# A change to a kernel

A Trainium2 kernel in raw Bass. Each change is traced through the code before it is run; then its result is given, and at the end why.

## The inputs

From the reference program:

~~~python
kernel_name = 'mk_conv_preact_d2_conv_nhwc128_r2_40e1d7'
_drawn_inputs = setup_inputs
def setup_inputs(seed: int=0):
    np.random.seed(seed)
    _w = jnp.asarray
    def _rec_inputs():
        import jax
        import jax.numpy as jnp
        _gk = jax.random.key(seed)
        x = -7.109e-05 + 0.9999 * jax.random.normal(jax.random.fold_in(_gk, 1), (16, 64, 128, 64), jnp.float32)
        return x
    x = _rec_inputs()
    def _L0_conv_setup():
        import jax, jax.numpy as jnp
        import numpy as np
        GAMMA = 4
        def _rel_indices(n):
            idx = jnp.arange(n, dtype=jnp.float32)
            d = idx[None, :] - idx[:, None]
            return jnp.stack([d, d * d], axis=-1)
        key = jax.random.key(seed)
        k1, k2, k3, k4 = jax.random.split(key, 4)
        b, w, n, c = (16, 64, 128, 64)
        x = jax.random.normal(k1, (b, w, n, c), dtype=jnp.float32)
        att_std = 0.01
        attention_centers = att_std * jax.random.normal(k2, (GAMMA, 1), dtype=jnp.float32)
        attention_spreads = 1.0 + att_std * jax.random.normal(k3, (GAMMA, 1), dtype=jnp.float32)
        token_proj_n_bias = 0.01 * jax.random.normal(k4, (1, n, 1), dtype=jnp.float32)
        return {'x': x, 'attention_centers': attention_centers, 'attention_spreads': attention_spreads, 'token_proj_n_bias': token_proj_n_bias}
    _L0_conv_all = _L0_conv_setup()
    _L0_conv_in = {k: v for k, v in _L0_conv_all.items() if k in ('attention_centers', 'attention_spreads', 'token_proj_n_bias')}
    del _L0_conv_all
    def _L1_conv_setup():
        import jax, jax.numpy as jnp
        import numpy as np
        B, H, W_DIM, C = (8, 64, 128, 64)
        K = 9
        def conv1d_same(y, W):
            return jax.lax.conv_general_dilated(y, W, window_strides=(1,), padding='SAME', dimension_numbers=('NWC', 'WIO', 'NWC'))
        key = jax.random.key(seed)
        kx, kw = jax.random.split(key)
        x = jax.random.normal(kx, (B, H, W_DIM, C), dtype=jnp.float32)
        W = jax.random.normal(kw, (K, C, C), dtype=jnp.float32) * 0.02
        return {'x': x, 'W': W}
    _L1_conv_all = _L1_conv_setup()
    _L1_conv_in = {k: v for k, v in _L1_conv_all.items() if k in ('W',)}
    del _L1_conv_all
    return {'x': x, 'L0_conv_attention_centers': _L0_conv_in['attention_centers'], 'L0_conv_attention_spreads': _L0_conv_in['attention_spreads'], 'L0_conv_token_proj_n_bias': _L0_conv_in['token_proj_n_bias'], 'L1_conv_W': _L1_conv_in['W']}
def setup_inputs(seed=0):
    import zlib
    import numpy as np
    out = dict(_drawn_inputs(seed))
    spreads = {}
    factors = {'L0_conv_attention_centers': 8.0,
     'L0_conv_attention_spreads': 8.0,
     'L0_conv_token_proj_n_bias': 7.959}
    for name, (base, spread) in spreads.items():
        noise = np.random.default_rng([zlib.crc32(name.encode()), seed]).standard_normal(out[name].shape)
        drawn = base * np.exp(spread * noise) if base else spread * noise
        out[name] = jnp.asarray(drawn.astype(out[name].dtype))
    for name, factor in factors.items():
        out[name] = (out[name] * factor).astype(out[name].dtype)
    return out
~~~

## The kernel

This version passes the check below. Parts that the changes do not touch are left out, as marked.

~~~python
import concourse.bass as bass
from concourse import mybir
from contextlib import ExitStack
def mix_and_scan_kernel(nc: bass.Bass, x: bass.AP, centers: bass.AP, spreads: bass.AP,
                        token_bias: bass.AP, conv_w: bass.AP, out: bass.AP):
    f32 = mybir.dt.float32
    f32r = mybir.dt.float32r
    i32 = mybir.dt.int32
    ALU = mybir.AluOpType
    ACT = mybir.ActivationFunctionType
    AX = mybir.AxisListType
    B, H, N, C = x.shape
    S = centers.shape[0]
    V = C // S
    K = conv_w.shape[0]
    PAD = (K - 1) // 2
    P = 128
    J = N // 2
    G = 32
    CG = C // G
    EPS = 1e-5
    D = PAD + 1
    EDGE = PAD // 2
    W = B // 2
    NS = 2
    WS = W // NS
    SW = WS * J
    STEPS = 8
    ITERS = H // STEPS
    CH = 4
    CR = H // CH
    CC = CR * C
    HR = CR // 2
    RG = 2
    GROUPS = STEPS // RG
    TU = 2 * CH
    HALF_COUNT = H // 2 * CG
    x_nat = x.rearrange("b h n c -> n b h c")
    out_pairs = out.rearrange("b h (j q) c -> b h j (q c)", q=2)
    with ExitStack() as ctx:
        def sb(name, shape, dt=f32):
            return ctx.enter_context(nc.sbuf_tensor(name, shape, dt))
        def pb(name):
            return ctx.enter_context(nc.psum_tensor(name, [P, 512], f32))
        def sem(name):
            return ctx.enter_context(nc.semaphore(name))
        x1_paired = sb("x1_paired", [P, H * W * J])
        rows = sb("rows", [P, 2, RG, W, J])
        x_sb = sb("x_sb", [P, 2, H * C])
        xs = sb("xs", [P, 2, CC])
        wh = sb("wh", [P, D, P], f32r)
        wl = sb("wl", [P, D, P], f32r)
        mix = sb("mix", [P, S, P])
        JP = J + 2 * EDGE
# ... lines 55 to 70 left out
        rstd1_c = sb("rstd1_c", [P, 2, G, CG])
# ... lines 72 to 81 left out
        bias_col = sb("bias_col", [P, 1])
# ... lines 83 to 86 left out
        w_raw = x1_paired[:, 0:D * P].rearrange("p (d m) -> p d m", d=D)
        at = D * P
        def scratch(n):
            nonlocal at
            at += n
            return x1_paired[:, at - n:at]
# ... lines 93 to 99 left out
        att_row = scratch(2 * S)
# ... lines 101 to 114 left out
        var1_ps = ps_small[:, G:2 * G]
        shift1_ps = ps_small[:, 64:65]
        mean2 = ps_small[:, 66:67]
        var2_ps = ps_small[:, 68:69]
        w_loaded = sem("w_loaded")
        small_loaded = sem("small_loaded")
        w_zeroed = sem("w_zeroed")
        w_high = sem("w_high")
        setup_dve = sem("setup_dve")
        consts = sem("consts")
        pool_chain = sem("pool_chain")
        pool_consts = sem("pool_consts")
        proj_ps = sem("proj_ps")
# ... lines 128 to 131 left out
        setup_done = sem("setup_done")
# ... lines 133 to 145 left out
        rstd1_c_ready = sem("rstd1_c_ready")
        mean_rstd_ready = sem("mean_rstd_ready")
        shift1_in_ps = sem("shift1_in_ps")
        shift1_ready = sem("shift1_ready")
        xs_ready = sem("xs_ready")
# ... lines 151 to 161 left out
        var2_ready = sem("var2_ready")
        rstd2_ready = sem("rstd2_ready")
        shift2_ready = sem("shift2_ready")
# ... lines 165 to 173 left out
        def x1_unit(wave, b, c, u):
            if wave == 1:
                v = x1_paired[:, bass.ds(b * (H * J) + (c * CR + u * HR) * J, HR * J)]
                return v.rearrange("p (h j) -> p h j", j=J)
            v = x1_paired[:, :].rearrange("p (h w j) -> p h w j", w=W, j=J)
            v = v[:, c * CR + u * HR:c * CR + (u + 1) * HR, bass.ds(b, 1), :]
            return v.rearrange("p h w j -> p h (w j)")
        def x1_rows(wave, it, row, n, b0, nb):
            if wave == 0:
                v = x1_paired[:, bass.ds(it * (STEPS * W * J) + row * W * J, n * W * J)]
                return v.rearrange("p (h w j) -> p h w j", h=n, w=W)[:, :, b0:b0 + nb, :]
            v = x1_paired[:, :].rearrange("p (w h j) -> p h w j", w=W, j=J)
            return v[:, bass.ds(it * STEPS + row, n), b0:b0 + nb, :]
        def alone(eng, done):
            eng.wait_ge(done, 1)
        def held(eng, n):
            return n if isinstance(n, int) else eng.to_reg(n)
        def is_zero(n):
            return isinstance(n, int) and n == 0
        def is_last(it):
            return isinstance(it, int) and it == ITERS - 1
        block = ctx.enter_context(nc.Block())
        @block.sync
        def _(sp):
            def load_chunk(b, e, c):
                if not (isinstance(b, int) and b < 2):
                    turned = held(sp, TU * b - 2 * TU + 2 * c + 2)
                    alone(sp, w_zeroed)
                    sp.wait_ge(in_turned, turned)
                sp.dma_start(x_sb[:, e, c * CC:(c + 1) * CC].rearrange("n (h c) -> n h c", c=C),
                             x_nat[:, bass.ds(b, 1), c * CR:(c + 1) * CR, :].rearrange("n b h c -> n (b h) c")
                             ).then_inc(x_loaded[e][c], 16)
            for c in range(CH):
                load_chunk(0, 0, c)
            sp.wait_ge(w_zeroed, 1)
            for q in range(2):
                for o in range(2):
                    ds = [d for d in range(D) if 0 <= 2 * d + q - o < K]
                    k0 = 2 * ds[0] + q - o
                    sp.dma_start(w_raw[q * C:(q + 1) * C, ds[0]:ds[-1] + 1, o * C:(o + 1) * C],
                                 conv_w[k0:k0 + 2 * len(ds) - 1:2, :, :].rearrange("k c o -> c k o")
                                 ).then_inc(w_loaded, 16)
            for c in range(CH):
                load_chunk(1, 1, c)
            with sp.Fori(1, W // 2) as pair:
                for e in range(2):
                    for c in range(CH):
                        load_chunk(2 * pair + e, e, c)
            for n in range(CH + 2):
                load_chunk(W + n // CH, n // CH, n % CH)
            def store_row(wave, h, t, buf):
                staged_rows = held(sp, t)
                alone(sp, w_zeroed)
                sp.wait_ge(out_staged, staged_rows)
                src = staged[:, buf, :].rearrange("p (m f) -> p m f", f=P)
                for e in range(2):
                    dst = out_pairs[wave * W + e:(wave + 1) * W:2, bass.ds(h, 1), :, :]
                    sp.dma_start(dst.rearrange("m h j f -> (h j) m f"),
                                 src[e * J:(e + 1) * J, :, :]).then_inc(stored[buf], 16)
            def iteration(wave, it, b, e, more):
                for i in range(STEPS):
                    if not (is_zero(it) and i == 0):
                        store_row(wave, it * STEPS + i - 1, (it + wave * ITERS) * STEPS + i, (i + 1) % 2)
                    if i in (0, 2) and more >= 1:
                        load_chunk(b + 1, 1 - e, 2 + i // 2)
                    if i in (4, 6) and more >= 2:
                        load_chunk(b + 2, e, (i - 4) // 2)
            for e in range(2):
                iteration(0, e, W + e, e, 2)
            with sp.Fori(1, ITERS // 2 - 1) as pair:
                for e in range(2):
                    iteration(0, 2 * pair + e, 2 * pair + (W + e), e, 2)
            for e in range(2):
                iteration(0, ITERS - 2 + e, B - 2 + e, e, 1 - e)
            store_row(0, H - 1, H, 1)
            iteration(1, 0, None, None, 0)
            with sp.Fori(1, ITERS) as it:
                iteration(1, it, None, None, 0)
            store_row(1, H - 1, 2 * H, 1)
            for n in range(2):
                sp.wait_ge(stored[n], 2 * H // 2 * 32)
        @block.gpsimd
        def _(pool):
            nc.gpsimd.memset(ident[:, :], 0.0).then_inc(pool_chain, 1)
            nc.gpsimd.memset(group_of, 0.0).then_inc(pool_chain, 1)
            pool.wait_ge(pool_chain, 2)
            nc.gpsimd.affine_select(out=ident[:, :], in_=ident[:, :], compare_op=ALU.not_equal, fill=1.0,
                                    base=0, pattern=[[-1, P]], channel_multiplier=1).then_inc(pool_consts, 1)
            n = 2
            for q in range(2):
                for e in range(CG):
# ... lines 265 to 267 left out
                    n += 1
                    pool.wait_ge(pool_chain, n)
            for q in range(2):
                for e in range(CG):
                    nc.gpsimd.tensor_copy(group_avg[:, q, :, e], group_of).then_inc(pool_consts, 1)
            nc.gpsimd.iota(dist_i, pattern=[[1, N]], base=0,
                           channel_multiplier=-1).then_inc(pool_consts, 1)
            def spread_rstd1(b):
                ready, read, own = held(pool, b + 1), held(pool, b), held(pool, 2 * b + 2)
                alone(pool, consts)
                pool.wait_ge(rstd1_ready, ready)
                if not is_zero(b):
                    pool.wait_ge(mean_rstd_ready, read)
                for q in range(2):
                    nc.gpsimd.tensor_copy(rstd1_c[:, q, :, :],
                                          rstd1[:, :].unsqueeze(2).to_broadcast([P, G, CG])
                                          ).then_inc(rstd1_c_ready, 1)
                pool.wait_ge(rstd1_c_ready, own)
            def scale_chunk(b, e, c):
                n = b * CH + c
                if not (isinstance(b, int) and n < 2):
                    for m in range(2):
                        pool.wait_ge(mix_done[m], n - 1)
                src = x_sb[:, e, c * CC:(c + 1) * CC].rearrange("p (h c) -> p h c", c=C)
                r = rstd1_c[:, 0, :, :].rearrange("p g e -> p (g e)").unsqueeze(1).to_broadcast([P, CR, C])
                nc.gpsimd.tensor_tensor(xs[:, c % 2, :].rearrange("p (h c) -> p h c", c=C), src, r,
                                        ALU.mult).then_inc(xs_ready, 1)
            def rstd2_of(b):
                pool.wait_ge(var2_ready, b + 1)
                nc.gpsimd.tensor_tensor(rstd2[:, bass.ds(b, 1)], var2[:, :], half_power[:, 0:1],
                                        ALU.pow).then_inc(rstd2_ready, 1)
            def prep(b, e, i, prev, more):
                if i % 2 == 1 and i < STEPS - 1:
                    scale_chunk(b, e, (i + 1) // 2)
                if i == 6 and prev:
                    rstd2_of(b - 1)
                if i == 7 and more:
                    spread_rstd1(b + 1)
                    scale_chunk(b + 1, 1 - e, 0)
            def add_carry(wave, it, i, s):
                t = (it + wave * ITERS) * STEPS + i
                pool.wait_ge(carry_ready[s], t + 1)
                if not is_zero(t):
                    pool.wait_ge(out_turned, t)
                nc.gpsimd.tensor_tensor(total[s][:, :].rearrange("p (w j) -> p w j", w=WS),
                                        x1_rows(wave, it, i, 1, s * WS, WS)[:, 0, :, :],
                                        carry[s][:, :].rearrange("p (w j) -> p w j", w=WS),
                                        ALU.add).then_inc(total_ready[s], 1)
            def iteration(wave, it, b, e, prev, more):
                for i in range(STEPS):
                    for s in range(NS):
                        add_carry(wave, it, i, s)
                    if b is not None:
                        prep(b, e, i, prev, more)
            pool.wait_ge(consts, 1)
            spread_rstd1(0)
            scale_chunk(0, 0, 0)
# ... lines 325 to 338 left out
                iteration(0, ITERS - 2 + e, B - 2 + e, e, True, e == 0)
            rstd2_of(B - 1)
            with pool.Fori(0, ITERS) as it:
                iteration(1, it, None, None, False, False)
        @block.scalar
        def _(act):
            act.dma_start(att_row[0:1, 0:S], centers.rearrange("s a -> a s")).then_inc(small_loaded, 16)
            act.dma_start(att_row[0:1, S:2 * S], spreads.rearrange("s a -> a s")).then_inc(small_loaded, 16)
            act.dma_start(bias_col[:, :], token_bias.rearrange("a n e -> n (a e)")).then_inc(small_loaded, 16)
            for s in range(S):
                act.wait_ge(score_ready, s + 1)
                nc.scalar.activation(prob[:, s, :], score[:, s, :], ACT.Exp, bias=neg_max[:, s:s + 1],
                                     accum_out=exp_sum[:, s:s + 1]).then_inc(prob_ready, 1)
            def std1_of(b):
                act.wait_ge(var1_ready, b + 1)
                nc.scalar.activation(std1[:, :], var1[:, :], ACT.Sqrt).then_inc(std1_ready, 1)
            def keep_in(b, e, wave, bw, c, u, free):
                n = b * CH + c
                act.wait_ge(shift1_ready, b + 1)
                half = held(act, 2 * n + u + 1)
                alone(act, setup_done)
                if free is not None:
                    for s in range(NS):
                        act.wait_ge(total_ready[s], free)
                act.wait_ge(in_turned, half)
                dst = x1_unit(wave, bw, c, u)
                for r in range(2):
# ... lines 366 to 370 left out
            def prep(b, e, wave, bw, i, prev, it):
                if i < 3 and prev:
                    c, u = (i + 5) // 2, (i + 5) % 2
                    keep_in(b - 1, 1 - e, wave, bw - 1, c, u, None if it is None else (it - 1) * STEPS + 2 * c + 2)
                if i >= 3:
                    c, u = (i - 3) // 2, (i - 3) % 2
                    keep_in(b, e, wave, bw, c, u, None if it is None else it * STEPS + 2 * c + 2)
            def finish(b, e, wave, bw, free):
                for n in range(5, TU):
                    keep_in(b, e, wave, bw, n // 2, n % 2, free)
            def norm_rows(wave, it, g, w):
                t = (it + wave * ITERS) * STEPS + g * RG
                if not (isinstance(t, int) and t < 2 * RG):
                    used = held(act, t - RG)
                    alone(act, setup_done)
                    for s in range(NS):
                        act.wait_ge(carry_ready[s], used)
                b = wave * W + w
                nc.scalar.activation(rows[:, g % 2, :, w, :], x1_rows(wave, it, g * RG, RG, w, 1)[:, :, 0, :],
                                     ACT.Identity, scale=rstd2[:, b:b + 1],
                                     bias=shift2[:, b:b + 1]).then_inc(rows_ready, 1)
            def stage_out(t, buf):
                act.wait_ge(out_turned, t)
                if not (isinstance(t, int) and t <= 2):
                    act.wait_ge(stored[buf], (t - 1 - buf) * 16)
                nc.scalar.activation(staged[:, buf, :], ps_out[:, :], ACT.Copy).then_inc(out_staged, 1)
            def iteration(wave, it, b, e, prev, more):
                first, last = is_zero(it), is_last(it)
                for i in range(STEPS):
                    t = (it + wave * ITERS) * STEPS + i
                    begins = first and i == 0
                    for s in range(NS):
                        if not (last and i == STEPS - 1):
                            act.wait_ge(carry_ready[s], t + 1)
                            nc.scalar.activation(carry_h[s][:, :, EDGE:EDGE + J],
                                                 carry[s][:, :].rearrange("p (w j) -> p w j", w=WS),
                                                 ACT.Copy).then_inc(high_ready[s], 1)
                        if s == 0 and not begins:
                            stage_out(t, (i + 1) % 2)
                        g = i // RG + 1
                        if not (last and g == GROUPS):
                            for k in range(2):
                                norm_rows(wave, it + g // GROUPS, g % GROUPS, (i % RG) * 2 * NS + 2 * s + k)
                        if s == 1 and i == 6 and more:
                            std1_of(b + 1)
                    if b is not None:
                        prep(b, e, 1, it, i, prev, it)
            def alone_prep(b, e, prev):
                for i in range(STEPS):
                    if i == 6:
                        std1_of(b + 1)
                    prep(b, e, 0, b, i, prev, None)
            act.wait_ge(setup_done, 1)
            std1_of(0)
            for e in range(2):
                alone_prep(e, e, e > 0)
            with act.Fori(1, W // 2) as pair:
                for e in range(2):
                    alone_prep(2 * pair + e, e, True)
            finish(W - 1, 1, 0, W - 1, None)
            act.wait_ge(shift2_ready, W)
            for w in range(W):
                norm_rows(0, 0, 0, w)
            for e in range(2):
                iteration(0, e, W + e, e, e > 0, True)
            with act.Fori(1, ITERS // 2 - 1) as pair:
                for e in range(2):
                    iteration(0, 2 * pair + e, 2 * pair + (W + e), e, True, True)
            for e in range(2):
                iteration(0, ITERS - 2 + e, B - 2 + e, e, True, e == 0)
            finish(B - 1, 1, 1, W - 1, H)
            stage_out(H, 1)
            act.wait_ge(shift2_ready, B)
            for w in range(W):
                norm_rows(1, 0, 0, w)
            iteration(1, 0, None, None, False, False)
            with act.Fori(1, ITERS - 1) as it:
                iteration(1, it, None, None, False, False)
            iteration(1, ITERS - 1, None, None, False, False)
            stage_out(2 * H, 1)
        @block.vector
        def _(dve):
            nc.vector.memset(w_raw, 0.0).then_inc(w_zeroed, 1)
            nc.vector.memset(half_power[:, :], -0.5).then_inc(consts, 1)
            nc.vector.memset(ones_row, 1.0)
            nc.vector.memset(inv256[:, :], 1.0 / (2 * P))
            nc.vector.memset(minus_avg[:, :], -1.0 / P)
            for s in range(NS):
                nc.vector.memset(carry_h[s][:, :, :].bitcast(f32), 0.0).then_inc(high_ready[s], 1)
                nc.vector.memset(carry_l[s][:, :, :].bitcast(f32), 0.0).then_inc(low_ready[s], 1)
            def stats1(b, e, half, first, count):
                for c in (2 * half, 2 * half + 1):
                    dve.wait_ge(x_loaded[e][c], 8 * (b - e) + 16)
                v = x_sb[:, e, 2 * half * CC:2 * (half + 1) * CC]
                v = v.rearrange("p (h m g e) -> p m h e g", m=G // 2, g=2, e=CG)
                for m in range(first, first + count):
                    ins = nc.vector.bn_stats(st1[:, half, 2 * m:2 * m + 2, :].rearrange("p g k -> p (g k)"),
                                             v[:, m, :, :, :])
                if half == 1 and first + count == G // 2:
                    ins.then_inc(stats1_done, 1)
            for half in range(2):
                stats1(0, 0, half, 0, G // 2)
            dve.wait_ge(small_loaded, 48)
            dve.wait_ge(pool_consts, 2 + 2 * CG)
            nc.vector.tensor_tensor(proj_row[0:1, 0:S], att_row[0:1, 0:S], att_row[0:1, S:2 * S], ALU.mult)
            nc.vector.tensor_scalar(proj_row[0:1, S:2 * S], att_row[0:1, S:2 * S], -0.5, None,
                                    ALU.mult).then_inc(setup_dve, 1)
            nc.vector.tensor_copy(dist, dist_i).then_inc(setup_dve, 1)
            dve.wait_ge(setup_dve, 2)
            nc.vector.tensor_tensor(dist2, dist, dist, ALU.mult).then_inc(setup_dve, 1)
            dve.wait_ge(proj_ps, 1)
            nc.vector.tensor_copy(proj, ps_small[:, 0:2 * S]).then_inc(setup_dve, 1)
            dve.wait_ge(setup_dve, 4)
            for s in range(S):
                nc.vector.tensor_scalar(lin[:, s, :], dist, proj[:, s:s + 1], None, ALU.mult).then_inc(setup_dve, 1)
            dve.wait_ge(setup_dve, 4 + S)
            for s in range(S):
                nc.vector.scalar_tensor_tensor(score[:, s, :], dist2, proj[:, S + s:S + s + 1], lin[:, s, :],
                                               ALU.mult, ALU.add).then_inc(setup_dve, 1)
            dve.wait_ge(setup_dve, 4 + 2 * S)
            nc.vector.reduce_max(peak, score, AX.X).then_inc(setup_dve, 1)
            dve.wait_ge(setup_dve, 5 + 2 * S)
            nc.vector.tensor_scalar(neg_max, peak, -1.0, None, ALU.mult).then_inc(score_ready, S)
            dve.wait_ge(prob_ready, S)
            nc.vector.reciprocal(inv_sum, exp_sum).then_inc(setup_dve, 1)
            dve.wait_ge(setup_dve, 6 + 2 * S)
            for s in range(S):
                nc.vector.tensor_scalar(posmap[:, s, :], prob[:, s, :], inv_sum[:, s:s + 1], None,
                                        ALU.mult).then_inc(posmap_ready, 1)
            dve.wait_ge(w_loaded, 64)
            nc.vector.tensor_copy(wh[:, :, :], w_raw).then_inc(w_high, 1)
            dve.wait_ge(w_high, 1)
            nc.vector.tensor_tensor(wl[:, :, :], w_raw, wh[:, :, :].bitcast(f32), ALU.subtract)
            dve.wait_ge(posmap_t, 1)
            turned = ps_in[0][:, :].rearrange("p (s m) -> p s m", s=S)
            nc.vector.tensor_copy(mix[:, :, :], turned).then_inc(setup_done, 1)
            def spread(row):
                return row.unsqueeze(1).unsqueeze(3).to_broadcast([P, 2, G, CG])
            def deviations1(b):
                dve.wait_ge(mean1_ps, b + 1)
                nc.vector.tensor_tensor(dev[:, :, :], st1[:, :, :, 1],
                                        mean1.unsqueeze(1).to_broadcast([P, 2, G]),
                                        ALU.subtract).then_inc(dev_ready, 1)
                dve.wait_ge(dev_ready, b + 1)
                nc.vector.tensor_tensor(dev2[:, :, :], dev[:, :, :], dev[:, :, :], ALU.mult).then_inc(dev2_ready, 1)
                dve.wait_ge(dev2_ready, b + 1)
                nc.vector.scalar_tensor_tensor(m2[:, :, :], dev2[:, :, :], float(HALF_COUNT), st1[:, :, :, 2],
                                               ALU.mult, ALU.add).then_inc(m2_ready, 1)
            def variance1(b):
                dve.wait_ge(var1_in_ps, b + 1)
                nc.vector.tensor_scalar(var1[:, :], var1_ps, 1.0 / HALF_COUNT, EPS, ALU.mult,
                                        ALU.add).then_inc(var1_ready, 1)
            def rstd1_of(b):
                dve.wait_ge(std1_ready, b + 1)
                nc.vector.reciprocal(guess1[:, :], std1[:, :]).then_inc(guess1_ready, 1)
                dve.wait_ge(guess1_ready, b + 1)
                nc.vector.scalar_tensor_tensor(square1[:, :], guess1[:, :], -0.5, guess1[:, :],
                                               ALU.mult, ALU.mult).then_inc(square1_ready, 1)
                dve.wait_ge(square1_ready, b + 1)
                nc.vector.tensor_tensor(ratio1[:, :], square1[:, :], var1[:, :], ALU.mult).then_inc(ratio1_ready, 1)
                dve.wait_ge(ratio1_ready, b + 1)
                nc.vector.scalar_tensor_tensor(rstd1[:, :], ratio1[:, :], 1.5, guess1[:, :],
                                               ALU.add, ALU.mult).then_inc(rstd1_ready, 1)
            def mean_rstd1(b):
                dve.wait_ge(rstd1_c_ready, 2 * b + 2)
                nc.vector.tensor_tensor(mean_rstd[:, :, :, :], spread(mean1), rstd1_c[:, :, :, :],
                                        ALU.mult).then_inc(mean_rstd_ready, 1)
            def keep_shift1(b, e):
                dve.wait_ge(shift1_in_ps, b + 1)
                if not (isinstance(b, int) and b < 2):
                    dve.wait_ge(in_kept, TU * b - TU)
                nc.vector.tensor_copy(shift1[:, e:e + 1], shift1_ps).then_inc(shift1_ready, 1)
            def mix_to_x1(b, e, c, m):
                dve.wait_ge(mix_done[m], b * CH + c + 1)
                v = x_sb[:, e, c * CC:(c + 1) * CC].rearrange("p (n s) -> p s n", s=S)[:, 2 * m:2 * m + 2, :]
                nc.vector.scalar_tensor_tensor(v, ps_mix[m][:, :].rearrange("p (s n) -> p s n", s=2),
                                               bias_col[:, 0:1], v, ALU.add, ALU.add).then_inc(x1_done[m], 1)
            def stats2(b, wave, bw, c, u):
                if c == 0 and u == 0 and not is_zero(b):
                    dve.wait_ge(mv_ready, b)
                dve.wait_ge(in_kept, 2 * (b * CH + c) + u + 1)
                nc.vector.bn_stats(st2[:, 2 * c + u, :], x1_unit(wave, bw, c, u)).then_inc(stats2_done, 1)
            def moments2(b):
                seen = held(dve, TU * b + TU)
                alone(dve, consts)
                dve.wait_ge(stats2_done, seen)
                nc.vector.bn_aggr(mv[:, :], st2[:, :, :].rearrange("p n k -> p (n k)")).then_inc(mv_ready, 1)
            def deviations2(b):
                dve.wait_ge(mean2_ps, b + 1)
                nc.vector.tensor_tensor(dev_c[:, :], mv[:, 0:1], mean2, ALU.subtract).then_inc(dev_c_ready, 1)
                nc.vector.tensor_copy(mean2_kept[:, :], mean2).then_inc(mean2_kept_ready, 1)
                dve.wait_ge(dev_c_ready, b + 1)
                nc.vector.scalar_tensor_tensor(var_p[:, :], dev_c[:, :], dev_c[:, 0:1], mv[:, 1:2],
                                               ALU.mult, ALU.add).then_inc(var_p_ready, 1)
            def variance2(b):
                dve.wait_ge(var2_in_ps, b + 1)
                nc.vector.tensor_scalar(var2[:, :], var2_ps, EPS, None, ALU.add).then_inc(var2_ready, 1)
            def shift2_of(b):
                dve.wait_ge(rstd2_ready, b + 1)
                dve.wait_ge(mean2_kept_ready, b + 1)
                nc.vector.scalar_tensor_tensor(shift2[:, bass.ds(b, 1)], mean2_kept[:, :], -1.0, rstd2[:, bass.ds(b, 1)],
                                               ALU.mult, ALU.mult).then_inc(shift2_ready, 1)
            def prep(b, e, wave, bw, i, gap, prev, more):
                if gap == 0 and (i > 0 or prev):
                    if i > 0:
                        mix_to_x1(b, e, (i - 1) // 2, (i - 1) % 2)
                    else:
                        mix_to_x1(b - 1, 1 - e, 3, 1)
                if i == 6 and gap == 0 and prev:
                    variance2(b - 1)
                if i == 7 and gap == 2 and prev:
                    shift2_of(b - 1)
                if i == 6 and gap == 2 and more:
                    deviations1(b + 1)
                if i == 6 and gap == 3 and more:
                    variance1(b + 1)
                if i == 7 and gap == 1 and more:
                    rstd1_of(b + 1)
                if i == 0 and gap == 0 and not is_zero(b):
                    mean_rstd1(b)
                if i == 1 and gap == 0 and not is_zero(b):
                    keep_shift1(b, e)
                if gap == 1:
                    if i >= 4:
                        stats2(b, wave, bw, (i - 4) // 2, (i - 4) % 2)
                    elif prev:
                        stats2(b - 1, wave, bw - 1, (i + 4) // 2, (i + 4) % 2)
                if i == 3 and gap == 3 and prev:
                    moments2(b - 1)
                if i == 5 and gap == 1 and prev:
                    deviations2(b - 1)
                if more and i < 4:
                    stats1(b + 1, 1 - e, 0, 4 * i + gap, 1)
                if more and 4 <= i < 6:
                    stats1(b + 1, 1 - e, 1, 8 * (i - 4) + 2 * gap, 2)
            def finish(b, e, wave, bw):
                mix_to_x1(b, e, 3, 1)
                for n in range(4, TU):
                    stats2(b, wave, bw, n // 2, n % 2)
                moments2(b)
                deviations2(b)
                variance2(b)
                shift2_of(b)
            def iteration(wave, it, b, e, prev, more):
                last = is_last(it)
                for i in range(STEPS):
                    t = (it + wave * ITERS) * STEPS + i
                    for s in range(NS):
                        dve.wait_ge(conv_done[s], t + 1)
                        if i % RG == 0:
                            dve.wait_ge(rows_ready, W // RG * t + W)
                        if not is_zero(t):
                            dve.wait_ge(total_ready[s], t)
                        nc.vector.scalar_tensor_tensor(
                            carry[s][:, :], ps_conv[s][:, 0:SW], 0.0,
                            rows[:, (i // RG) % 2, i % RG, s * WS:(s + 1) * WS, :].rearrange("p w j -> p (w j)"),
                            ALU.max, ALU.add).then_inc(carry_ready[s], 1)
                        if b is not None:
                            prep(b, e, 1, it, i, 2 * s, prev, more)
                        if not (last and i == STEPS - 1):
                            dve.wait_ge(high_ready[s], t + 2)
                            nc.vector.tensor_tensor(carry_l[s][:, :, EDGE:EDGE + J],
                                                    carry[s][:, :].rearrange("p (w j) -> p w j", w=WS),
                                                    carry_h[s][:, :, EDGE:EDGE + J].bitcast(f32),
                                                    ALU.subtract).then_inc(low_ready[s], 1)
                        if b is not None:
                            prep(b, e, 1, it, i, 2 * s + 1, prev, more)
            def alone_prep(b, e, prev):
                for i in range(STEPS):
                    for gap in range(4):
                        prep(b, e, 0, b, i, gap, prev, True)
            deviations1(0)
            variance1(0)
            rstd1_of(0)
            mean_rstd1(0)
            keep_shift1(0, 0)
            for e in range(2):
                alone_prep(e, e, e > 0)
            with dve.Fori(1, W // 2) as pair:
                for e in range(2):
                    alone_prep(2 * pair + e, e, True)
            finish(W - 1, 1, 0, W - 1)
            for e in range(2):
# ... lines 654 to 667 left out
        def _(pe):
            pe.wait_ge(setup_dve, 1)
            nc.tensor.matmul(ps_small[:, 0:2 * S], ones_row[0:1, :], proj_row[0:1, :],
                             start=True, stop=True).then_inc(proj_ps, 1)
            pe.wait_ge(posmap_ready, S)
            pe.wait_ge(pool_consts, 1)
            for s in range(S):
                ins = nc.tensor.transpose(ps_in[0][:, s * P:(s + 1) * P], posmap[:, s, :], ident[:, :])
            ins.then_inc(posmap_t, 1)
            pe.wait_ge(setup_done, 1)
            def average(ps, weights, srcs, done):
                for n, v in enumerate(srcs):
                    ins = nc.tensor.matmul(ps, weights, v, start=(n == 0), stop=(n == len(srcs) - 1))
                ins.then_inc(done, 1)
            def mix_bank(b, c, m):
                n = b * CH + c
                pe.wait_ge(xs_ready, n + 1)
                if not is_zero(n):
                    pe.wait_ge(x1_done[m], n)
                for s in (2 * m, 2 * m + 1):
                    ins = nc.tensor.matmul(ps_mix[m][:, (s % 2) * CR * V:(s % 2 + 1) * CR * V],
                                           mix[:, s, :], xs[:, c % 2, s:CC:S], start=True, stop=True)
                ins.then_inc(mix_done[m], 1)
            def turn_in(b, e, c, u):
                n = b * CH + c
                for m in range(2):
                    pe.wait_ge(x1_done[m], n + 1)
                if not is_zero(n):
                    pe.wait_ge(in_kept, 2 * n - 1 + u)
                for k in range(HR // 2):
                    at = c * CC + (u * HR + 2 * k) * C
                    ins = nc.tensor.transpose(ps_in[u][:, k * P:(k + 1) * P], x_sb[:, e, at:at + P], ident[:, :])
                ins.then_inc(in_turned, 1)
            def mean1_of(b):
                pe.wait_ge(stats1_done, b + 1)
                average(mean1, inv256[:, :], [st1[:, half, :, 1] for half in range(2)], mean1_ps)
            def var1_of(b):
                pe.wait_ge(m2_ready, b + 1)
                average(var1_ps, inv256[:, :], [m2[:, half, :] for half in range(2)], var1_in_ps)
            def shift1_of(b):
                pe.wait_ge(mean_rstd_ready, b + 1)
                average(shift1_ps, mean_rstd[:, :, :, :].rearrange("p q g e -> p (q g e)"),
                        [minus_avg[:, :]], shift1_in_ps)
            def mean2_of(b):
                pe.wait_ge(mv_ready, b + 1)
                average(mean2, group_avg[:, :, :, :].rearrange("p q g e -> p (q g e)"), [mv[:, 0:1]], mean2_ps)
            def var2_of(b):
                pe.wait_ge(var_p_ready, b + 1)
                average(var2_ps, group_avg[:, :, :, :].rearrange("p q g e -> p (q g e)"), [var_p[:, :]], var2_in_ps)
            def prep(b, e, i, after, prev, more):
                if after == 0:
                    if i == 6 and more:
                        if prev:
                            pe.wait_ge(var2_ready, b)
                        mean1_of(b + 1)
                    if i < 3 and prev:
                        turn_in(b - 1, 1 - e, (i + 5) // 2, (i + 5) % 2)
                    if i >= 3:
                        turn_in(b, e, (i - 3) // 2, (i - 3) % 2)
                else:
                    mix_bank(b, i // 2, i % 2)
                    if i == 0 and not is_zero(b):
                        shift1_of(b)
                    if i == 4 and prev:
                        mean2_of(b - 1)
                    if i == 5 and prev:
                        var2_of(b - 1)
                    if i == 6 and more:
                        var1_of(b + 1)
            def finish(b, e):
                for n in range(5, TU):
                    turn_in(b, e, n // 2, n % 2)
                mean2_of(b)
                var2_of(b)
            def turn_out(t):
                if not (isinstance(t, int) and t <= 1):
                    pe.wait_ge(out_staged, t - 1)
                for s in range(NS):
                    pe.wait_ge(total_ready[s], t)
                    for m in range(WS // 2):
                        ins = nc.tensor.transpose(ps_out[:, s * SW + m * P:s * SW + (m + 1) * P],
                                                  total[s][:, m * P:(m + 1) * P], ident[:, :])
                ins.then_inc(out_turned, 1)
            def convolve(t, s):
                pe.wait_ge(high_ready[s], t + 1)
                for w in (wh, wl):
                    for d in range(D):
                        nc.tensor.matmul(ps_conv[s][:, 0:SW], w[:, d, :], carry_h[s][:, :, d:d + J],
                                         start=(w is wh and d == 0), stop=False)
                pe.wait_ge(low_ready[s], t + 1)
                for d in range(D):
                    ins = nc.tensor.matmul(ps_conv[s][:, 0:SW], wh[:, d, :], carry_l[s][:, :, d:d + J],
                                           start=False, stop=(d == D - 1))
                ins.then_inc(conv_done[s], 1)
            def iteration(wave, it, b, e, prev, more):
                for i in range(STEPS):
                    t = (it + wave * ITERS) * STEPS + i
                    for s in range(NS):
                        convolve(t, s)
                        if s == 0 and not (i == 0 and is_zero(it)):
                            turn_out(t)
                        if b is not None:
                            prep(b, e, i, s, prev, more)
            def alone_prep(b, e, prev):
                for i in range(STEPS):
                    for after in range(2):
                        prep(b, e, i, after, prev, True)
# ... lines 775 to 777 left out
            for e in range(2):
                alone_prep(e, e, e > 0)
            with pe.Fori(1, W // 2) as pair:
                for e in range(2):
                    alone_prep(2 * pair + e, e, True)
            finish(W - 1, 1)
            for e in range(2):
                iteration(0, e, W + e, e, e > 0, True)
            with pe.Fori(1, ITERS // 2 - 1) as pair:
                for e in range(2):
                    iteration(0, 2 * pair + e, 2 * pair + (W + e), e, True, True)
            for e in range(2):
                iteration(0, ITERS - 2 + e, B - 2 + e, e, True, e == 0)
# ... lines 791 to 796 left out
_INS = ['x', 'L0_conv_attention_centers', 'L0_conv_attention_spreads', 'L0_conv_token_proj_n_bias', 'L1_conv_W']
_OUTS = [((16, 64, 128, 64), 'float32')]
def kernel(**inputs):
# ... lines 800 to 805 left out
    for name in _INS:
        a = _np.ascontiguousarray(inputs[name])
        arrays[f"in_{name}_dram"] = a
        args.append(nc.dram_tensor(f"in_{name}_dram", a.shape, _mybir.dt.from_np(a.dtype), kind="ExternalInput").ap())
    for i, (shape, dtype) in enumerate(_OUTS):
        dt = _mybir.dt.from_np(_np.dtype(dtype))
        args.append(nc.dram_tensor(f"out_{i}_dram", shape, dt, kind="ExternalOutput").ap())
# ... lines 813 to 816 left out
~~~

## The check

Each version is built for the chip and then run in the instruction-level simulator with its race detector on. The run must end, and the outputs must be finite and agree with the reference within bounds. A version can fail by a data race, a semaphore race, a deadlock, NaN or inf, wrong values, a read of memory that it has not written, or a refusal by the build. The simulator fills memory that was never written with NaN and refuses most reads of bytes that still belong to an earlier tile. The race detector takes semaphore waits and drains, with what follows from them, as order. Queue order serves between TensorE's matmuls and transposes, except in the row-tile case below; on another engine it does not order a compute instruction's write after an earlier compute instruction's read, whatever the distance. It also counts as data races, when nothing orders them, two engines on one PSUM bank and 32-partition quadrant, reads included; two matmuls from different row tiles of one tiling mode into one bank and quadrant; and two Pool instructions in which different Q7 cores both read or both write the same 16 partitions, the cores being counted from each operand's start partition. A wait on an engine's compute instruction covers its earlier compute instructions. Most reads of SBUF or PSUM bytes last written under another tensor's name are refused, padding included.

## Change 1, to the kernel above

~~~diff
--- before.py
+++ after.py
@@ -118,6 +118,8 @@
         var2_ps = ps_small[:, 68:69]
         w_loaded = sem("w_loaded")
         small_loaded = sem("small_loaded")
+        bias_loaded = sem("bias_loaded")
+        mix_ready = sem("mix_ready")
         w_zeroed = sem("w_zeroed")
         w_high = sem("w_high")
         setup_dve = sem("setup_dve")
@@ -203,8 +205,11 @@
                 sp.dma_start(x_sb[:, e, c * CC:(c + 1) * CC].rearrange("n (h c) -> n h c", c=C),
                              x_nat[:, bass.ds(b, 1), c * CR:(c + 1) * CR, :].rearrange("n b h c -> n (b h) c")
                              ).then_inc(x_loaded[e][c], 16)
+            sp.dma_start(att_row[0:1, 0:S], centers.rearrange("s a -> a s")).then_inc(small_loaded, 16)
+            sp.dma_start(att_row[0:1, S:2 * S], spreads.rearrange("s a -> a s")).then_inc(small_loaded, 16)
             for c in range(CH):
                 load_chunk(0, 0, c)
+            sp.dma_start(bias_col[:, :], token_bias.rearrange("a n e -> n (a e)")).then_inc(bias_loaded, 16)
             sp.wait_ge(w_zeroed, 1)
             for q in range(2):
                 for o in range(2):
@@ -288,10 +293,15 @@
                 if not (isinstance(b, int) and n < 2):
                     for m in range(2):
                         pool.wait_ge(mix_done[m], n - 1)
-                src = x_sb[:, e, c * CC:(c + 1) * CC].rearrange("p (h c) -> p h c", c=C)
-                r = rstd1_c[:, 0, :, :].rearrange("p g e -> p (g e)").unsqueeze(1).to_broadcast([P, CR, C])
-                nc.gpsimd.tensor_tensor(xs[:, c % 2, :].rearrange("p (h c) -> p h c", c=C), src, r,
-                                        ALU.mult).then_inc(xs_ready, 1)
+                r = rstd1_c[:, 0, :, :].rearrange("p g e -> p (g e)").rearrange("p (v s) -> p v s", s=S)
+                for m in range(2):
+                    heads = slice(2 * m, 2 * m + 2)
+                    src = x_sb[:, e, c * CC:(c + 1) * CC].rearrange("p (n s) -> p n s", s=S)[:, :, heads]
+                    dst = xs[:, c % 2, :].rearrange("p (n s) -> p n s", s=S)[:, :, heads]
+                    nc.gpsimd.tensor_tensor(dst.rearrange("p (h v) s -> p h v s", v=V),
+                                            src.rearrange("p (h v) s -> p h v s", v=V),
+                                            r[:, :, heads].unsqueeze(1).to_broadcast([P, CR, V, 2]),
+                                            ALU.mult).then_inc(xs_ready, 1)
             def rstd2_of(b):
                 pool.wait_ge(var2_ready, b + 1)
                 nc.gpsimd.tensor_tensor(rstd2[:, bass.ds(b, 1)], var2[:, :], half_power[:, 0:1],
@@ -342,9 +352,6 @@
                 iteration(1, it, None, None, False, False)
         @block.scalar
         def _(act):
-            act.dma_start(att_row[0:1, 0:S], centers.rearrange("s a -> a s")).then_inc(small_loaded, 16)
-            act.dma_start(att_row[0:1, S:2 * S], spreads.rearrange("s a -> a s")).then_inc(small_loaded, 16)
-            act.dma_start(bias_col[:, :], token_bias.rearrange("a n e -> n (a e)")).then_inc(small_loaded, 16)
             for s in range(S):
                 act.wait_ge(score_ready, s + 1)
                 nc.scalar.activation(prob[:, s, :], score[:, s, :], ACT.Exp, bias=neg_max[:, s:s + 1],
@@ -411,25 +418,25 @@
                         if not (last and g == GROUPS):
                             for k in range(2):
                                 norm_rows(wave, it + g // GROUPS, g % GROUPS, (i % RG) * 2 * NS + 2 * s + k)
-                        if s == 1 and i == 6 and more:
+                        if s == 1 and i == 7 and more:
                             std1_of(b + 1)
                     if b is not None:
                         prep(b, e, 1, it, i, prev, it)
             def alone_prep(b, e, prev):
                 for i in range(STEPS):
-                    if i == 6:
+                    if i == 7:
                         std1_of(b + 1)
                     prep(b, e, 0, b, i, prev, None)
+            std1_of(0)
             act.wait_ge(setup_done, 1)
-            std1_of(0)
             for e in range(2):
                 alone_prep(e, e, e > 0)
             with act.Fori(1, W // 2) as pair:
                 for e in range(2):
                     alone_prep(2 * pair + e, e, True)
             finish(W - 1, 1, 0, W - 1, None)
-            act.wait_ge(shift2_ready, W)
             for w in range(W):
+                act.wait_ge(shift2_ready, w + 1)
                 norm_rows(0, 0, 0, w)
             for e in range(2):
                 iteration(0, e, W + e, e, e > 0, True)
@@ -440,8 +447,8 @@
                 iteration(0, ITERS - 2 + e, B - 2 + e, e, True, e == 0)
             finish(B - 1, 1, 1, W - 1, H)
             stage_out(H, 1)
-            act.wait_ge(shift2_ready, B)
             for w in range(W):
+                act.wait_ge(shift2_ready, W + w + 1)
                 norm_rows(1, 0, 0, w)
             iteration(1, 0, None, None, False, False)
             with act.Fori(1, ITERS - 1) as it:
@@ -468,9 +475,7 @@
                                              v[:, m, :, :, :])
                 if half == 1 and first + count == G // 2:
                     ins.then_inc(stats1_done, 1)
-            for half in range(2):
-                stats1(0, 0, half, 0, G // 2)
-            dve.wait_ge(small_loaded, 48)
+            dve.wait_ge(small_loaded, 32)
             dve.wait_ge(pool_consts, 2 + 2 * CG)
             nc.vector.tensor_tensor(proj_row[0:1, 0:S], att_row[0:1, 0:S], att_row[0:1, S:2 * S], ALU.mult)
             nc.vector.tensor_scalar(proj_row[0:1, S:2 * S], att_row[0:1, S:2 * S], -0.5, None,
@@ -491,19 +496,17 @@
             nc.vector.reduce_max(peak, score, AX.X).then_inc(setup_dve, 1)
             dve.wait_ge(setup_dve, 5 + 2 * S)
             nc.vector.tensor_scalar(neg_max, peak, -1.0, None, ALU.mult).then_inc(score_ready, S)
+            stats1(0, 0, 0, 0, G // 2)
             dve.wait_ge(prob_ready, S)
             nc.vector.reciprocal(inv_sum, exp_sum).then_inc(setup_dve, 1)
             dve.wait_ge(setup_dve, 6 + 2 * S)
             for s in range(S):
                 nc.vector.tensor_scalar(posmap[:, s, :], prob[:, s, :], inv_sum[:, s:s + 1], None,
                                         ALU.mult).then_inc(posmap_ready, 1)
-            dve.wait_ge(w_loaded, 64)
-            nc.vector.tensor_copy(wh[:, :, :], w_raw).then_inc(w_high, 1)
-            dve.wait_ge(w_high, 1)
-            nc.vector.tensor_tensor(wl[:, :, :], w_raw, wh[:, :, :].bitcast(f32), ALU.subtract)
+            stats1(0, 0, 1, 0, G // 2)
             dve.wait_ge(posmap_t, 1)
             turned = ps_in[0][:, :].rearrange("p (s m) -> p s m", s=S)
-            nc.vector.tensor_copy(mix[:, :, :], turned).then_inc(setup_done, 1)
+            nc.vector.tensor_copy(mix[:, :, :], turned).then_inc(mix_ready, 1)
             def spread(row):
                 return row.unsqueeze(1).unsqueeze(3).to_broadcast([P, 2, G, CG])
             def deviations1(b):
@@ -576,19 +579,17 @@
                         mix_to_x1(b, e, (i - 1) // 2, (i - 1) % 2)
                     else:
                         mix_to_x1(b - 1, 1 - e, 3, 1)
-                if i == 6 and gap == 0 and prev:
-                    variance2(b - 1)
                 if i == 7 and gap == 2 and prev:
                     shift2_of(b - 1)
-                if i == 6 and gap == 2 and more:
+                if i == 6 and gap == 3 and more:
                     deviations1(b + 1)
-                if i == 6 and gap == 3 and more:
+                if i == 7 and gap == 1 and more:
                     variance1(b + 1)
-                if i == 7 and gap == 1 and more:
+                if i == 7 and gap == 3 and more:
                     rstd1_of(b + 1)
-                if i == 0 and gap == 0 and not is_zero(b):
+                if i == 0 and gap == 2 and not is_zero(b):
                     mean_rstd1(b)
-                if i == 1 and gap == 0 and not is_zero(b):
+                if i == 2 and gap == 0 and not is_zero(b):
                     keep_shift1(b, e)
                 if gap == 1:
                     if i >= 4:
@@ -597,8 +598,10 @@
                         stats2(b - 1, wave, bw - 1, (i + 4) // 2, (i + 4) % 2)
                 if i == 3 and gap == 3 and prev:
                     moments2(b - 1)
-                if i == 5 and gap == 1 and prev:
+                if i == 4 and gap == 3 and prev:
                     deviations2(b - 1)
+                if i == 5 and gap == 3 and prev:
+                    variance2(b - 1)
                 if more and i < 4:
                     stats1(b + 1, 1 - e, 0, 4 * i + gap, 1)
                 if more and 4 <= i < 6:
@@ -642,8 +645,14 @@
             deviations1(0)
             variance1(0)
             rstd1_of(0)
+            dve.wait_ge(w_loaded, 64)
+            nc.vector.tensor_copy(wh[:, :, :], w_raw).then_inc(w_high, 1)
+            dve.wait_ge(w_high, 1)
+            nc.vector.tensor_tensor(wl[:, :, :], w_raw, wh[:, :, :].bitcast(f32),
+                                    ALU.subtract).then_inc(setup_done, 1)
             mean_rstd1(0)
             keep_shift1(0, 0)
+            dve.wait_ge(bias_loaded, 16)
             for e in range(2):
                 alone_prep(e, e, e > 0)
             with dve.Fori(1, W // 2) as pair:
@@ -674,14 +683,14 @@
             for s in range(S):
                 ins = nc.tensor.transpose(ps_in[0][:, s * P:(s + 1) * P], posmap[:, s, :], ident[:, :])
             ins.then_inc(posmap_t, 1)
-            pe.wait_ge(setup_done, 1)
+            pe.wait_ge(mix_ready, 1)
             def average(ps, weights, srcs, done):
                 for n, v in enumerate(srcs):
                     ins = nc.tensor.matmul(ps, weights, v, start=(n == 0), stop=(n == len(srcs) - 1))
                 ins.then_inc(done, 1)
             def mix_bank(b, c, m):
                 n = b * CH + c
-                pe.wait_ge(xs_ready, n + 1)
+                pe.wait_ge(xs_ready, 2 * n + m + 1)
                 if not is_zero(n):
                     pe.wait_ge(x1_done[m], n)
                 for s in (2 * m, 2 * m + 1):
@@ -716,24 +725,24 @@
                 average(var2_ps, group_avg[:, :, :, :].rearrange("p q g e -> p (q g e)"), [var_p[:, :]], var2_in_ps)
             def prep(b, e, i, after, prev, more):
                 if after == 0:
-                    if i == 6 and more:
-                        if prev:
-                            pe.wait_ge(var2_ready, b)
-                        mean1_of(b + 1)
                     if i < 3 and prev:
                         turn_in(b - 1, 1 - e, (i + 5) // 2, (i + 5) % 2)
                     if i >= 3:
                         turn_in(b, e, (i - 3) // 2, (i - 3) % 2)
+                    if i == 7 and more:
+                        var1_of(b + 1)
                 else:
                     mix_bank(b, i // 2, i % 2)
-                    if i == 0 and not is_zero(b):
+                    if i == 1 and not is_zero(b):
                         shift1_of(b)
                     if i == 4 and prev:
                         mean2_of(b - 1)
                     if i == 5 and prev:
                         var2_of(b - 1)
                     if i == 6 and more:
-                        var1_of(b + 1)
+                        if prev:
+                            pe.wait_ge(var2_ready, b)
+                        mean1_of(b + 1)
             def finish(b, e):
                 for n in range(5, TU):
                     turn_in(b, e, n // 2, n % 2)
@@ -781,6 +790,7 @@
                 for e in range(2):
                     alone_prep(2 * pair + e, e, True)
             finish(W - 1, 1)
+            pe.wait_ge(setup_done, 1)
             for e in range(2):
                 iteration(0, e, W + e, e, e > 0, True)
             with pe.Fori(1, ITERS // 2 - 1) as pair:
~~~

### Trace

1. Hunks in order.
 - New semaphores `bias_loaded`, `mix_ready`.
 - SP now issues the `att_row` and `bias_col` DMAs; `small_loaded` ends at 32.
 - `scale_chunk` becomes two Pool instructions, one per head pair, each incrementing `xs_ready`. They touch `xs`, `x_sb` and `rstd1_c[:, 0]`.
 - ACT loses its three DMAs. `std1_of(b + 1)` moves from i=6 to i=7, and `std1_of(0)` goes ahead of the `setup_done` wait. The `shift2_ready` waits become one per image.
 - DVE setup: `stats1(0, …)` is interleaved, `mix` signals `mix_ready`, and wh/wl move after `rstd1_of(0)` and signal `setup_done`. A `bias_loaded` wait is added.
 - DVE prep: `variance2`, `deviations1`, `variance1`, `rstd1_of`, `mean_rstd1`, `keep_shift1` and `deviations2` change slots.
 - PE: `mix_ready` wait, `xs_ready` at `2 * n + m + 1`, the small matmuls move, and `setup_done` is awaited before the first convolution.

2. Setup loads. DVE waits `small_loaded` 32 = 2 × 16, which matches the two remaining increments. `bias_col` is first read in `mix_to_x1`, after `dve.wait_ge(bias_loaded, 16)`. `att_row` is scratch taken after `w_raw`, so the memset of `w_raw` does not touch it. These close.

3. Weights. wh and wl are read only in `convolve`; PE waits `setup_done` after `finish(W - 1, 1)`. `w_raw` lies in `x1_paired`, which `keep_in` overwrites. ACT waits `setup_done` before `alone_prep`, and that increment sits on the subtraction, the last reader of `w_raw`. Closed by `ALU.subtract).then_inc(setup_done, 1)`.

4. Does setup deadlock? DVE issues `score_ready`, then `stats1` half 0, then waits `prob_ready`; ACT runs the Exp activations without other waits. PE transposes after `posmap_ready`, DVE copies `mix`, and PE passes `mix_ready` 1. `deviations1(0)` and `variance1(0)` need PE's first averages (the call lines 775 to 777 are left out). ACT's `std1_of(0)` needs `var1_ready` 1 and no longer waits for `setup_done`, which now comes after `rstd1_of(0)`. That move is needed, and it is made. No cycle in the printed lines.

5. `ps_small`, one bank shared by PE writes and DVE reads. For a middle image b:
 - PE `shift1_of(b)` waits `mean_rstd_ready` b+1, behind DVE's read of `mean1`.
 - `mean2_of(b-1)` waits `mv_ready` b from i=3 gap 3, behind `keep_shift1` at i=2.
 - `var2_of` waits `var_p_ready`, behind both reads of `mean2`.
 - `mean1_of(b+1)` waits `var2_ready` b, behind the `variance2` read.
 - `var1_of(b+1)` waits `m2_ready`, behind `deviations1`.
 For b=0, `mean1_of(1)` waits `stats1_done` 2, given at i=5 gap 3, after `keep_shift1(0, 0)`. DVE's reads each wait for the matching PE increment. The bank is ordered.

6. Deadlock in the steady slots. DVE at i=6 gap 3 needs PE's `mean1_of` at i=6 after=1, which needs only `stats1_done` from i=5. DVE at i=7 gap 1 needs `var1_of` at PE i=7 after=0, which precedes `convolve(7, 1)` and needs `m2_ready` from i=6. ACT `std1_of` follows at i=7, after its s=1 high copy; DVE `rstd1_of` sits at gap 3, after its wait on that high copy. Pool `spread_rstd1(b + 1)` comes at the end of its i=7. DVE then meets `mean_rstd1` at i=0 gap 2. No cycle.

7. Split `scale_chunk`: shapes. With S=4, V=16, CR=16, each operand is [128, 16, 16, 2], all in SBUF, legal on Pool. `xs_ready` counts 2 per chunk: chunk n, half m reaches 2n+m+1, as PE waits. PE's mix for m reads heads 2m and 2m+1, the half just written. Rewriting `xs` slot c % 2 still waits `mix_done[m]` n-1 for both m. These close.

8. The same split also reads `rstd1_c[:, 0]` twice. When does Pool rewrite it? `spread_rstd1(b + 1)` at i=7 issues `tensor_copy(rstd1_c[:, q, :, :], …)`, q=0 first. Are both reads of image b's chunk 3 ordered before it? Pool queue order alone does not put a compute instruction's write after an earlier compute instruction's read in this check.
 Trip b=0, in alone_prep: Pool i=5 issues `scale_chunk(0, 0, 3)`, whose halves raise `xs_ready` to 7 and 8. At i=6 `prev` is false for image 0, so no `rstd2_of`. At i=7 `spread_rstd1(1)` waits `consts`, `rstd1_ready` 2 and `mean_rstd_ready` 1.
 - `mean_rstd_ready` 1 comes from `mean_rstd1(0)`, before any of these scales matters.
 - `rstd1_ready` 2 comes from DVE `rstd1_of(1)`, i=7 gap 3. Behind it on DVE lies `mix_to_x1(0, 0, 3, 0)` at i=7 gap 0, waiting `mix_done[0]` 4. PE gives that from `mix_bank(0, 3, 0)`, waiting `xs_ready` 2*3+0+1 = 7: the first half only.
 - The other inputs of `rstd1_of(1)` are `std1_ready` 2, from `var1_ready` 2, from `var1_in_ps` 2, from PE `var1_of(1)` at i=7 after=0. PE reaches `xs_ready` 8 only in `mix_bank(0, 3, 1)` at i=7 after=1, later.
 - DVE meets `mix_done[1]` 4 only at image 1, i=0 gap 0.
 So nothing observes the second half before the q=0 copy overwrites heads 2 and 3 of `rstd1_c`.
 Before the change a single instruction gave `xs_ready` 4 for the whole chunk, and the `mix_done[0]` wait covered it.

9. Is it also open for later images? For b≥1 Pool issues `rstd2_of(b - 1)` at i=6, after the scale; DVE `shift2_of(b - 1)` waits `rstd2_ready` b at i=7 gap 2, before `rstd1_of(b + 1)` at gap 3. A wait on a later Pool instruction covers its earlier ones, so these are ordered. Only b=0 lacks the link. The Pool driver (lines 325 to 338) is partly left out; the printed `prep` adds no other wait, and image 0 has no image before it for `rstd2_of`.

10. Remaining places. ACT's waits `w + 1` and `W + w + 1` on `shift2_ready` cover each image's rstd2, shift2 and stored rows. The single buffers `var1`, `std1`, `guess1` and `dev` are rewritten only after waits that follow their readers (`ratio1_ready`, `var1_ready`, `rstd1_c_ready`, `dev2_ready`). No further fault.

11. Weighing. Building, setup order, PSUM and the wait counts hold. The one fault is the Pool write-after-read on `rstd1_c` between the second half of image 0's chunk 3 and the spread for image 1. It does not depend on timing, because no semaphore path exists on any schedule, and it is met early in the run. The forecast is that the race detector reports a data race; the doubt that remains lies in the unprinted Pool lines.

Verdict before the run: it fails with a data race (chance of passing: 10 in 100).

### Result

The version failed with a data race.

~~~text
RaceCondition: Single-core race (core 0)
WRITE(rstd1_c) without proper synchronization with prior op READ(rstd1_c) which is Pool instruction #27, but this WRITE is only synchronized with Pool instructions through #26.
Prior Instruction I-889 :  PL TensorTensor out=[dt.float32@xs_set+1026:[[2048, 128], [4, 256], [1, 2]]] in=[dt.float32@x_sb_set+3074:[[8192, 128], [4, 256], [1, 2]], dt.float32@rstd1_c_set+2:[[128, 128], [0, 16], [4, 16], [1, 2]]] op=AluOpType.mult  update:S[xs_ready]++1
Current Instruction I-893 :  PL TensorCopy wait:S[mean_rstd_ready]>=1 out=[dt.float32@rstd1_c_set:[[128, 128], [1, 64]]] in=[dt.float32@rstd1_set:[[32, 128], [1, 32], [0, 2]]]  update:S[rstd1_c_ready]++1
~~~

## Trying a fix

Step 8 found this fault: I-889, reading `rstd1_c_set+2`, is the second half of image 0's chunk 3, and I-893 is the q=0 copy of `spread_rstd1(1)`, ordered only through Pool #26. The repair can supply a wait for `xs_ready` 8, or `TU * (b + 1)` generally; `prev` is false for image 8 too.

~~~diff
--- before.py
+++ after.py
@@ -313,4 +313,5 @@
                     rstd2_of(b - 1)
                 if i == 7 and more:
+                    pool.wait_ge(xs_ready, TU * b + TU)
                     spread_rstd1(b + 1)
                     scale_chunk(b + 1, 1 - e, 0)
~~~

Each chunk raises `xs_ready` by 2, so after chunk 3 of image b it stands at 8b + 8, which is `TU * b + TU`. Only earlier Pool instructions give that count, so the wait adds no cycle and covers both halves for images 0 and 8 alike. The count peaks at 128. What remains is one more register-valued wait and any later fault hidden by the early stop, perhaps in left-out lines; a pass is likely. Chance of passing: 87 in 100.

The patched version passed the check.

The run confirms that `TU * b + TU` on `xs_ready` cures the fault; the patched version was not run on a chip. For image 0 it newly orders the copies after the whole last scale; for the later images other waits already gave that order. "`prev` is false for image 8 too" guesses at Pool's left-out driver, and no gap follows: DVE waits `total_ready` 7 before `rstd1_of(9)`, so the wait is redundant there. No other printed place needs mending.

## Why change 1 failed

The deciding rule is the check's: off TensorE, queue order does not order a compute instruction's write after an earlier compute instruction's read. Before the change one Pool instruction covered the whole chunk, so DVE's wait for `mix_done[0]` 4 protected the read.

On a chip the harm is doubtful: all operands start at partition 0, and the Trainium skill's GPSIMD page has each core take the next instruction only when its own share is finished (not run).

The trace in hindsight. Step 8 decided it, and it holds. Step 9 has one false sentence: "For b≥1 Pool issues `rstd2_of(b - 1)` at i=6". For b=8 `prev` is `e > 0`, false, in the printed ACT and PE iterations, and likely in Pool's unprinted one. Image 8 is ordered differently: DVE at i=7 waits `total_ready` 7, raised by the Pool add at i=6, after the chunk 3 scale at i=5. So its "Only b=0 lacks the link" holds of the ordering, though not of the `rstd2_of` wait, which image 8 likely lacks too.

Two smaller slips change nothing. Step 6's "needs only `stats1_done` from i=5" leaves out `var2_ready` b, which PE also waits for when `prev` holds and which `variance2` gives at i=5 gap 3. Step 3's "read only in `convolve`" leaves out DVE's subtraction, which reads wh behind `w_high`.

The failing run settles the doubt about lines 325 to 338 for image 0: they add no covering wait. The patched version's pass showed no second fault behind the first.

To carry over. When one Pool instruction is split in two, check every wait that used to cover the whole, such as the one guarding a shared operand's next rewrite, to see whether it now observes only the first half. Test the first image and any wave start separately, since their extra links differ.
